# A change to a kernel

A Trainium2 kernel in Tile for eight cores. Each change is traced through the code before it is run; then its result is given, and at the end why.

## The inputs

From the reference program:

~~~python
kernel_name = 'mk_seq_preln_d1_jaxref_r8_a8c573'
_drawn_inputs = setup_float32
def setup_float32(seed: int=0):
    np.random.seed(seed)
    _w = jnp.asarray
    def _L0_attn_setup():
        import jax, jax.numpy as jnp
        import numpy as np
        B, T, E, H = (2, 256, 128, 16)
        D = E // H
        key = jax.random.key(0)
        k = jax.random.split(key, 6)
        return {'x': jax.random.normal(k[0], (B, T, E), dtype=jnp.float32), 'w_att_val': jax.random.normal(k[1], (H, D, D), dtype=jnp.float32) * (6.0 / D) ** 0.5, 'wv_w': jax.random.normal(k[2], (E, E), dtype=jnp.float32) * E ** (-0.5), 'wv_b': jnp.zeros((E,), dtype=jnp.float32), 'out_w': jax.random.normal(k[3], (E, E), dtype=jnp.float32) * E ** (-0.5), 'out_b': jnp.zeros((E,), dtype=jnp.float32)}
    _L0_attn_in = _L0_attn_setup()
    def _L0_ffn_setup():
        import jax, jax.numpy as jnp
        import numpy as np
        B, T, C, E, K, CAP, H = (8, 256, 128, 8, 2, 512, 512)
        key = jax.random.key(0)
        ks = jax.random.split(key, 6)
        s = 0.02
        return {'x': jax.random.normal(ks[0], (B, T, C), jnp.float32), 'rw1': s * jax.random.normal(ks[1], (C, H), jnp.float32), 'rb1': jnp.zeros((H,), jnp.float32), 'rw2': s * jax.random.normal(ks[2], (H, E), jnp.float32), 'rb2': jnp.zeros((E,), jnp.float32), 'ew1': s * jax.random.normal(ks[3], (E, C, H), jnp.float32), 'eb1': jnp.zeros((E, H), jnp.float32), 'ew2': s * jax.random.normal(ks[4], (E, H, C), jnp.float32), 'eb2': jnp.zeros((E, C), jnp.float32)}
    _L0_ffn_in = _L0_ffn_setup()
    _d = {'L0_attn_x': _L0_attn_in['x'], 'L0_attn_w_att_val': _L0_attn_in['w_att_val'], 'L0_attn_wv_w': _L0_attn_in['wv_w'], 'L0_attn_wv_b': _L0_attn_in['wv_b'], 'L0_attn_out_w': _L0_attn_in['out_w'], 'L0_attn_out_b': _L0_attn_in['out_b'], 'L0_ffn_rw1': _L0_ffn_in['rw1'], 'L0_ffn_rb1': _L0_ffn_in['rb1'], 'L0_ffn_rw2': _L0_ffn_in['rw2'], 'L0_ffn_rb2': _L0_ffn_in['rb2'], 'L0_ffn_ew1': _L0_ffn_in['ew1'], 'L0_ffn_eb1': _L0_ffn_in['eb1'], 'L0_ffn_ew2': _L0_ffn_in['ew2'], 'L0_ffn_eb2': _L0_ffn_in['eb2']}
    _x0 = _d['L0_attn_x']
    _d['L0_attn_x'] = jax.random.normal(jax.random.fold_in(jax.random.key(0), 1), (8, 512, 128), dtype=_x0.dtype)
    del _x0
    return _d
def setup_float32(seed=0):
    import zlib
    import numpy as np
    out = dict(_drawn_inputs(seed))
    spreads = {'L0_attn_wv_b': (0.0, 0.1),
     'L0_attn_out_b': (0.0, 0.1),
     'L0_ffn_rb1': (0.0, 0.1),
     'L0_ffn_rb2': (0.0, 0.1),
     'L0_ffn_eb1': (0.0, 0.757),
     'L0_ffn_eb2': (0.0, 0.1)}
    factors = {'L0_ffn_ew1': 2.693}
    for name, (base, spread) in spreads.items():
        noise = np.random.default_rng([zlib.crc32(name.encode()), seed]).standard_normal(out[name].shape)
        drawn = base * np.exp(spread * noise) if base else spread * noise
        out[name] = jnp.asarray(drawn.astype(out[name].dtype))
    for name, factor in factors.items():
        out[name] = (out[name] * factor).astype(out[name].dtype)
    return out
def setup_inputs():
    return {k: jnp.asarray(v).astype(jnp.bfloat16) for k, v in setup_float32(0).items()}
~~~

## The kernel

This version passes the check below.

~~~python
import numpy as np
import ml_dtypes
import concourse.bass as bass
import concourse.tile as tile
from concourse import mybir
from concourse.replica_groups import get_dma_mask_from_physical
from concourse.libnrt import CoreAddress, logical_to_physical_core_id
BF = mybir.dt.bfloat16
F32 = mybir.dt.float32
AF = mybir.ActivationFunctionType
OP = mybir.AluOpType
PSUM = bass.MemoryType.PSUM
def input_shard_spec():
    return {"L0_attn_x": (("core_a", "core_b", "hbm"), None, None)}
def kernel(tc, ins, outs):
    nc = tc.nc
    out = outs[0]
    x_d = ins["L0_attn_x"]
    NCH, NH, D, E, NE, HID = 4, 16, 8, 128, 8, 512
    cmat = np.zeros((128, 256), np.float32)
    cmat[:, 0:128] = np.eye(128)
    cmat[:, 128:256] = np.triu(np.ones((128, 128)), 1)
    cmat_d = nc.inline_tensor(cmat.astype(ml_dtypes.bfloat16), name="cmat")
    rk = np.zeros((8, 8, 128), np.float32)
    for p in range(8):
        rk[p, :p, :] = 1.0
    rk_d = nc.inline_tensor(rk, name="rankmask")
    with (
        tc.tile_pool(name="const", bufs=1) as cp,
        tc.tile_pool(name="pp", bufs=3) as pp,
        tc.tile_pool(name="wk", bufs=2) as wk,
        tc.tile_pool(name="sc", bufs=2, space=PSUM) as scp,
        tc.tile_pool(name="zp", bufs=2, space=PSUM) as zp,
        tc.tile_pool(name="mp", bufs=1, space=PSUM) as mp,
        tc.tile_pool(name="op", bufs=1, space=PSUM) as op_,
    ):
        xt = cp.tile([128, NCH, E], BF, name="xt")
        nc.sync.dma_start(out=xt[:], in_=x_d.rearrange("b (p c) e -> p (b c) e", c=NCH))
        cm = cp.tile([128, 256], BF, name="cm")
        nc.sync.dma_start(out=cm[:], in_=cmat_d[:])
        ident, tri = cm[:, 0:128], cm[:, 128:256]
        wbd = cp.tile([128, 4, 128], BF, name="wbd")
        nc.gpsimd.memset(wbd[:], 0.0)
        watt = ins["L0_attn_w_att_val"].rearrange("(g j) d e -> j d g e", j=4)
        for j in range(4):
            nc.sync.dma_start(out=wbd[32 * j:32 * j + 8, :, 32 * j:32 * j + 8], in_=watt[j])
        wvn = cp.tile([128, 128], BF, name="wvn")
        nc.sync.dma_start(out=wvn[:], in_=ins["L0_attn_wv_w"][:, :])
        won = cp.tile([128, 128], BF, name="won")
        nc.sync.dma_start(out=won[:], in_=ins["L0_attn_out_w"][:, :])
        wvb = cp.tile([128, 1], BF, name="wvb")
        nc.sync.dma_start(out=wvb[:], in_=ins["L0_attn_wv_b"].rearrange("(p o) -> p o", o=1))
        rows = cp.tile([1, 128 + 8], BF, name="rows")
        nc.sync.dma_start(out=rows[:, 0:128], in_=ins["L0_attn_out_b"].rearrange("(o e) -> o e", o=1))
        nc.sync.dma_start(out=rows[:, 128:136], in_=ins["L0_ffn_rb2"].rearrange("(o e) -> o e", o=1))
        outb, rb2 = rows[:, 0:128], rows[:, 128:136]
        wraw = cp.tile([128, 9, HID], BF, name="wraw")
        wlast = cp.tile([128, 9, HID], BF, name="wlast")
        w1 = cp.tile([128, 9, HID], BF, name="w1")
        w2 = cp.tile([128, NE, 4, E], BF, name="w2")
        rw2 = cp.tile([128, 4, NE], BF, name="rw2")
        b2b = cp.tile([128, NE, E], BF, name="b2b")
        rw1_d, ew1_d = ins["L0_ffn_rw1"], ins["L0_ffn_ew1"]
        nc.gpsimd.dma_start(out=wraw[:, 0, :], in_=rw1_d[:, :])
        nc.gpsimd.dma_start(out=wlast[:, 0, :], in_=rw1_d[127:128, :].broadcast_to([128, HID]))
        nc.gpsimd.dma_start(out=wraw[:, 1:9, :], in_=ew1_d.rearrange("e c h -> c e h"))
        nc.gpsimd.dma_start(
            out=wlast[:, 1:9, :],
            in_=ew1_d[:, 127:128, :].rearrange("e c h -> c e h").broadcast_to([128, NE, HID]),
        )
        nc.gpsimd.dma_start(out=rw2[:], in_=ins["L0_ffn_rw2"].rearrange("(j p) e -> p j e", p=128))
        nc.gpsimd.dma_start(out=w2[:], in_=ins["L0_ffn_ew2"].rearrange("e (j p) c -> p e j c", p=128))
        nc.gpsimd.dma_start(
            out=b2b[:],
            in_=ins["L0_ffn_eb2"].rearrange("(o e) c -> o e c", o=1).broadcast_to([128, NE, E]),
        )
        pid = nc.sync.partition_id()
        rmask = cp.tile([8, 128], F32, name="rmask")
        nc.sync.dma_start(out=rmask[:], in_=rk_d[bass.ds(pid, 1)].rearrange("o r m -> (o r) m"))
        cnt_sb = cp.tile([1, 8], F32, name="cnt_sb")
        cnt_all = cp.tile([8, 8], F32, name="cnt_all")
        mine = cp.tile([128, NCH, E], BF, name="mine")
        fin = cp.tile([128, 8, NCH * E], BF, name="fin")
        nc.vector.memset(fin[:].bitcast(mybir.dt.uint32), 0)
        ones_row = cp.tile([1, 128], BF, name="ones_row")
        nc.vector.memset(ones_row[:], 1.0)
        ones_col = cp.tile([128, 1], BF, name="ones_col")
        nc.vector.memset(ones_col[:], 1.0)
        eps = cp.tile([128, 1], F32, name="eps")
        nc.vector.memset(eps[:], 1e-5)
        groups = [list(range(8))]
        with tc.collective(replica_groups=groups, sems=2, shared_outs=[cnt_all[:], fin[:]]) as cc:
            s_cnt, s_fin = cc.sems
            xpad = cp.tile([128, NCH, NH, 32], BF, name="xpad")
            nc.gpsimd.memset(xpad[:].bitcast(mybir.dt.uint32), 0)
            nc.gpsimd.memset(xpad[:, :, :, 8:9], 1.0)
            st = wk.tile([128, NCH, 6], F32, name="st")
            mv = wk.tile([128, NCH, 2], F32, name="mv")
            for c in range(NCH):
                nc.vector.bn_stats(out=st[:, c, :], in_=xt[:, c, :])
            for c in range(NCH):
                nc.vector.bn_aggr(out=mv[:, c, :], in_=st[:, c, :])
            lnv = wk.tile([128, NCH], F32, name="lnv")
            rstd = wk.tile([128, NCH], F32, name="rstd")
            nc.scalar.preload_act_table_set("natural_log_exp_and_others")
            nc.scalar.activation(lnv[:], mv[:, :, 1], AF.Ln, bias=eps[:])
            nc.scalar.activation(rstd[:], lnv[:], AF.Exp, scale=-0.5)
            for c in range(NCH):
                nc.vector.tensor_scalar(
                    out=xpad[:, c, :, 0:8],
                    in0=xt[:, c, :].rearrange("p (h d) -> p h d", d=8),
                    scalar1=mv[:, c, 0:1], scalar2=rstd[:, c:c + 1],
                    op0=OP.subtract, op1=OP.mult,
                )
            xg = cp.tile([128, 4, 512], BF, name="xg")
            xw = cp.tile([128, 4, 512], BF, name="xw")
            scale = 1.0 / float(np.sqrt(8.0))
            def make_group(g):
                t = zp.tile([128, 512], BF, name="z")
                for c in range(NCH):
                    nc.tensor.transpose(t[:, 128 * c:128 * c + 128], xpad[:, c, 4 * g:4 * g + 4, :], ident)
                nc.vector.tensor_copy(out=xg[:, g, :], in_=t[:])
                t2 = zp.tile([128, 512], F32, name="z")
                nc.tensor.matmul(t2[:], lhsT=wbd[:, g, :], rhs=xg[:, g, :], start=True, stop=True)
                if g == 0:
                    nc.scalar.activation(xw[:, g, :], t2[:], AF.Copy, scale=scale)
                else:
                    nc.vector.tensor_scalar(out=xw[:, g, :], in0=t2[:], scalar1=scale, scalar2=None, op0=OP.mult)
            wvT = cp.tile([128, 128], BF, name="wvT")
            woT = cp.tile([128, 128], BF, name="woT")
            xT = cp.tile([128, 512], BF, name="xT")
            vaug = cp.tile([128, NCH, NH, 9], BF, name="vaug")
            xres = cp.tile([128, NCH, E], F32, name="xres")
            nc.gpsimd.memset(vaug[:, :, :, 8:9], 1.0)
            make_group(0)
            t = zp.tile([128, 256], BF, name="z")
            nc.tensor.transpose(t[:, 0:128], wvn[:], ident)
            nc.tensor.transpose(t[:, 128:256], won[:], ident)
            nc.vector.tensor_copy(out=wvT[:], in_=t[:, 0:128])
            nc.vector.tensor_copy(out=woT[:], in_=t[:, 128:256])
            t = zp.tile([128, 512], BF, name="z")
            xn = cp.tile([128, NCH, 128], BF, name="xn")
            nc.gpsimd.tensor_copy(out=xn[:].rearrange("p c (h d) -> p (c h) d", d=8), in_=xpad[:, :, :, 0:8].rearrange("p c h d -> p (c h) d"))
            for c in range(NCH):
                nc.tensor.transpose(t[:, 128 * c:128 * c + 128], xn[:, c, :], ident)
            nc.vector.tensor_copy(out=xT[:], in_=t[:])
            t = zp.tile([128, NCH, NH, 8], F32, name="z")
            for c in range(NCH):
                nc.tensor.matmul(t[:, c, :, :], lhsT=xT[:, 128 * c:128 * c + 128], rhs=wvT[:], start=True, stop=True)
            nc.vector.tensor_copy(out=vaug[:, :, :, 0:8], in_=t[:])
            for g in range(1, 4):
                make_group(g)
            t = zp.tile([128, 128], F32, name="z")
            nc.tensor.matmul(t[:], lhsT=wvb[:].broadcast_to([128, 128]), rhs=woT[:], start=True, stop=False)
            nc.tensor.matmul(t[:], lhsT=ones_row[:], rhs=outb, start=False, stop=True)
            cb = cp.tile([128, 128], F32, name="cb")
            nc.vector.tensor_copy(out=cb[:], in_=t[:])
            for c in range(NCH):
                nc.gpsimd.tensor_tensor(out=xres[:, c, :], in0=xt[:, c, :], in1=cb[:], op=OP.add)
            for i in range(9):
                nc.gpsimd.tensor_tensor(out=w1[:, i, :], in0=wraw[:, i, :], in1=wlast[:, i, :], op=OP.subtract)
            nc.gpsimd.dma_start(out=w1[127:128, 0, :], in_=ins["L0_ffn_rb1"].rearrange("(o h) -> o h", o=1))
            nc.gpsimd.dma_start(out=w1[127:128, 1:9, :], in_=ins["L0_ffn_eb1"].rearrange("(o e) h -> o e h", o=1))
            x1 = cp.tile([128, NCH, E], F32, name="x1")
            x2T = cp.tile([128, NCH, 128], BF, name="x2T")
            yall = cp.tile([128, NCH, NE, E], BF, name="yall")
            mask = cp.tile([128, NCH, NE], BF, name="mask")
            gate = cp.tile([128, NCH, NE], F32, name="gate")
            x2 = [cp.tile([128, 128], BF, name=f"x2_{i}") for i in range(2)]
            for i in range(2):
                nc.gpsimd.memset(x2[i][:, 127:128], 1.0)
            ops_ = {}
            def scores(c, u):
                g, q = divmod(u, 2)
                ps = scp.tile([128, 2, 4, 128], F32, name="s")
                for s in range(4):
                    for jj in range(2):
                        r0 = 32 * (2 * q + jj)
                        nc.tensor.matmul(
                            ps[:, jj, s, :],
                            lhsT=xg[r0:r0 + 9, g, 128 * s:128 * s + 128],
                            rhs=xw[r0:r0 + 9, g, 128 * c:128 * c + 128],
                            start=True, stop=True,
                        )
                pt = pp.tile([128, 2, 4, 128], BF, name="p")
                nc.scalar.activation(pt[:], ps[:], AF.Exp)
                return pt
            def pv(c, u, pt):
                if u == 0:
                    ops_[c] = op_.tile([128, NH, 9], F32, name="o")
                for jj in range(2):
                    h = 2 * u + jj
                    for s in range(4):
                        nc.tensor.matmul(
                            ops_[c][:, h, :], lhsT=pt[:, jj, s, :], rhs=vaug[:, s, h, :],
                            start=(s == 0), stop=(s == 3),
                        )
            def post(c):
                o = ops_[c]
                rz = wk.tile([128, NH, 1], F32, name="rz")
                nc.vector.reciprocal(out=rz[:], in_=o[:, :, 8:9])
                on = wk.tile([128, NH, 8], BF, name="on")
                nc.vector.tensor_tensor(out=on[:], in0=o[:, :, 0:8], in1=rz[:].broadcast_to([128, NH, 8]), op=OP.mult)
                t = zp.tile([128, 128], BF, name="z")
                nc.tensor.transpose(t[:], on[:].rearrange("p h d -> p (h d)"), ident)
                oT = wk.tile([128, 128], BF, name="oT")
                nc.vector.tensor_copy(out=oT[:], in_=t[:])
                t = zp.tile([128, 128], F32, name="z")
                nc.tensor.matmul(t[:], lhsT=oT[:], rhs=woT[:], start=True, stop=True)
                nc.vector.tensor_tensor(out=x1[:, c, :], in0=t[:], in1=xres[:, c, :], op=OP.add)
                st2 = wk.tile([128, 6], F32, name="st2")
                mv2 = wk.tile([128, 2], F32, name="mv2")
                nc.vector.bn_stats(out=st2[:], in_=x1[:, c, :])
                nc.vector.bn_aggr(out=mv2[:], in_=st2[:])
                l2 = wk.tile([128, 1], F32, name="l2")
                r2 = wk.tile([128, 1], F32, name="r2")
                nc.scalar.activation(l2[:], mv2[:, 1:2], AF.Ln, bias=eps[:])
                nc.scalar.activation(r2[:], l2[:], AF.Exp, scale=-0.5)
                xx = x2[c % 2]
                nc.vector.tensor_scalar(
                    out=xx[:, 0:127], in0=x1[:, c, 0:127], scalar1=mv2[:, 0:1], scalar2=r2[:],
                    op0=OP.subtract, op1=OP.mult,
                )
                t = zp.tile([128, 128], BF, name="z")
                nc.tensor.transpose(t[:], xx[:], ident)
                nc.vector.tensor_copy(out=x2T[:, c, :], in_=t[:])
                z = zp.tile([128, 4, 128], F32, name="z")
                for j in range(4):
                    nc.tensor.matmul(z[:, j, :], lhsT=w1[:, 0, 128 * j:128 * j + 128], rhs=x2T[:, c, :], start=True, stop=True)
                hr = wk.tile([128, 4, 128], BF, name="hr")
                nc.vector.tensor_scalar(out=hr[:], in0=z[:], scalar1=0.0, scalar2=None, op0=OP.max)
                lg = zp.tile([128, 8], F32, name="z")
                for j in range(4):
                    nc.tensor.matmul(lg[:], lhsT=hr[:, j, :], rhs=rw2[:, j, :], start=(j == 0), stop=False)
                nc.tensor.matmul(lg[:], lhsT=ones_row[:], rhs=rb2, start=False, stop=True)
                ls = wk.tile([128, 8], F32, name="ls")
                nc.vector.tensor_copy(out=ls[:], in_=lg[:])
                mx = wk.tile([128, 8], F32, name="mx")
                nc.vector.max(out=mx[:], in_=ls[:])
                nc.vector.tensor_scalar(out=mask[:, c, :], in0=ls[:], scalar1=mx[:, 1:2], scalar2=None, op0=OP.is_ge)
                ng = wk.tile([128, 1], F32, name="ng")
                nc.vector.tensor_scalar(out=ng[:], in0=mx[:, 0:1], scalar1=-1.0, scalar2=None, op0=OP.mult)
                ex = wk.tile([128, 8], F32, name="ex")
                nc.scalar.activation(ex[:], ls[:], AF.Exp, bias=ng[:])
                eg = wk.tile([128, 8], F32, name="eg")
                sm = wk.tile([128, 1], F32, name="sm")
                nc.vector.scalar_tensor_tensor(
                    out=eg[:], in0=ls[:], scalar=mx[:, 1:2], in1=ex[:], op0=OP.is_ge, op1=OP.mult, accum_out=sm[:],
                )
                rs = wk.tile([128, 1], F32, name="rs")
                nc.vector.reciprocal(out=rs[:], in_=sm[:])
                nc.vector.tensor_scalar(out=gate[:, c, :], in0=eg[:], scalar1=rs[:], scalar2=None, op0=OP.mult)
            ys = {}
            def ffn(c, e, tail):
                z = zp.tile([128, 4, 128], F32, name="z")
                for j in range(4):
                    nc.tensor.matmul(z[:, j, :], lhsT=w1[:, 1 + e, 128 * j:128 * j + 128], rhs=x2T[:, c, :], start=True, stop=True)
                hh = pp.tile([128, 4, 128], BF, name="h")
                if tail and e % 2 == 0:
                    nc.scalar.activation(hh[:], z[:], AF.Relu)
                else:
                    nc.vector.tensor_scalar(out=hh[:], in0=z[:], scalar1=0.0, scalar2=None, op0=OP.max)
                if e % 4 == 0:
                    ys[c] = mp.tile([128, 4, E], F32, name="m")
                for j in range(4):
                    nc.tensor.matmul(ys[c][:, e % 4, :], lhsT=hh[:, j, :], rhs=w2[:, e, j, :], start=(j == 0), stop=(j == 3))
                if e % 4 == 3:
                    nc.vector.tensor_tensor(out=yall[:, c, e - 3:e + 1, :], in0=ys[c][:], in1=b2b[:, e - 3:e + 1, :], op=OP.add)
            prev = None
            for c in range(NCH):
                for u in range(8):
                    pt = scores(c, u)
                    if prev is not None:
                        pv(*prev)
                        if prev[1] == 7:
                            post(prev[0])
                    prev = (c, u, pt)
                    k = 8 * c + u - 11
                    if 0 <= k:
                        ffn(k // 8, k % 8, False)
            pv(*prev)
            post(3)
            cps = zp.tile([1, 8], F32, name="z")
            for c in range(NCH):
                nc.tensor.matmul(cps[:], lhsT=ones_col[:], rhs=mask[:, c, :], start=(c == 0), stop=(c == 3))
            nc.vector.tensor_copy(out=cnt_sb[:], in_=cps[:])
            inc = cc.remote_dma_broadcast_einops(cnt_all[:], cnt_sb[:], remote_sem=s_cnt, repeat="R p c -> S (R p) c")
            cc.wait_inc(s_cnt, inc, acquire=[cnt_all[:]])
            for k in range(21, 32):
                ffn(k // 8, k % 8, True)
            po = op_.tile([128, NCH, NE], F32, name="o")
            for cq in range(NCH):
                nc.tensor.matmul(
                    po[:], lhsT=tri, rhs=mask[:, cq:cq + 1, :].broadcast_to([128, NCH, NE]), start=(cq == 0), stop=False,
                )
            for cq in range(NCH):
                for c in range(cq + 1, NCH):
                    nc.tensor.matmul(po[:, c, :], lhsT=ident, rhs=mask[:, cq, :], start=False, stop=False)
            for c in range(NCH):
                nc.tensor.matmul(po[:, c, :], lhsT=rmask[:], rhs=cnt_all[:], start=False, stop=(c == 3))
            gk = wk.tile([128, NCH, NE], F32, name="gk")
            nc.vector.scalar_tensor_tensor(out=gk[:], in0=po[:], scalar=512.0, in1=gate[:], op0=OP.is_lt, op1=OP.mult)
            for c in range(NCH):
                acc = wk.tile([128, E], F32, name="acc")
                nc.vector.scalar_tensor_tensor(
                    out=acc[:], in0=yall[:, c, 0, :], scalar=gk[:, c, 0:1], in1=x1[:, c, :], op0=OP.mult, op1=OP.add)
                for e in range(1, NE):
                    last = e == NE - 1
                    nxt = mine[:, c, :] if last else wk.tile([128, E], F32, name="acc")[:]
                    nc.vector.scalar_tensor_tensor(
                        out=nxt, in0=yall[:, c, e, :], scalar=gk[:, c, e:e + 1], in1=acc[:] if e == 1 else cur,
                        op0=OP.mult, op1=OP.add)
                    cur = nxt
            for arm in tc.SwitchCoreId([mybir.EngineType.Pool], n=128):
                r = arm.logical % 8
                if r == 0:
                    total = 0
                    for q in range(1, 8):
                        sender = logical_to_physical_core_id(arm.logical + q, 0)
                        total += bin(get_dma_mask_from_physical(sender, arm.pa.phys)).count("1")
                    cc.wait_inc(s_fin, total, acquire=[fin[:]])
                else:
                    tgt = CoreAddress.from_physical(logical_to_physical_core_id(arm.logical - r, 0))
                    tp = logical_to_physical_core_id(arm.logical - r, 0)
                    cc.remote_dma(
                        fin[:, r, :], mine[:].rearrange("p c e -> p (c e)"), remote_sem=s_fin,
                        pid=tgt.pnc, routing_id=tgt.rid,
                        dma_engine_mask=get_dma_mask_from_physical(arm.pa.phys, tp),
                    )
            ov = out.rearrange("b (p c) e -> p b (c e)", c=NCH)
            nc.sync.dma_start(out=ov[:, 0, :], in_=mine[:].rearrange("p c e -> p (c e)"))
            nc.sync.dma_start(out=ov[:, 1:8, :], in_=fin[:, 1:8, :])
~~~

## The check

Each version is built for the chip and then run in the instruction-level simulator with its race detector on. The run must end, and the outputs must be finite and agree with the reference within bounds. A version can fail by a data race, a semaphore race, a deadlock, NaN or inf, wrong values, a read of memory that it has not written, or a refusal by the build. The simulator fills memory that was never written with NaN and refuses most reads of bytes that still belong to an earlier tile. Tile gives a tile its slot at its first write; tiles of one tag take their slots in the order in which the code first writes them, while other ready work may be reordered; a deadlock over slots is found when the kernel is built.

## Change 1, to the kernel above

~~~diff
--- before.py
+++ after.py
@@ -17,14 +17,17 @@
     out = outs[0]
     x_d = ins["L0_attn_x"]
     NCH, NH, D, E, NE, HID = 4, 16, 8, 128, 8, 512
-    cmat = np.zeros((128, 256), np.float32)
+    cmat = np.zeros((128, 272), np.float32)
     cmat[:, 0:128] = np.eye(128)
     cmat[:, 128:256] = np.triu(np.ones((128, 128)), 1)
+    cmat[np.arange(128), 256 + np.arange(128) // 8] = 1.0
     cmat_d = nc.inline_tensor(cmat.astype(ml_dtypes.bfloat16), name="cmat")
     rk = np.zeros((8, 8, 128), np.float32)
     for p in range(8):
         rk[p, :p, :] = 1.0
     rk_d = nc.inline_tensor(rk, name="rankmask")
+    SCALE = 1.0 / float(np.sqrt(8.0))
+    groups = [list(range(8))]
     with (
         tc.tile_pool(name="const", bufs=1) as cp,
         tc.tile_pool(name="pp", bufs=3) as pp,
@@ -35,65 +38,74 @@
         tc.tile_pool(name="op", bufs=1, space=PSUM) as op_,
     ):
         xt = cp.tile([128, NCH, E], BF, name="xt")
-        nc.sync.dma_start(out=xt[:], in_=x_d.rearrange("b (p c) e -> p (b c) e", c=NCH))
-        cm = cp.tile([128, 256], BF, name="cm")
-        nc.sync.dma_start(out=cm[:], in_=cmat_d[:])
-        ident, tri = cm[:, 0:128], cm[:, 128:256]
-        wbd = cp.tile([128, 4, 128], BF, name="wbd")
-        nc.gpsimd.memset(wbd[:], 0.0)
-        watt = ins["L0_attn_w_att_val"].rearrange("(g j) d e -> j d g e", j=4)
-        for j in range(4):
-            nc.sync.dma_start(out=wbd[32 * j:32 * j + 8, :, 32 * j:32 * j + 8], in_=watt[j])
+        cm = cp.tile([128, 272], BF, name="cm")
+        watt = cp.tile([128, 8], BF, name="watt")
         wvn = cp.tile([128, 128], BF, name="wvn")
-        nc.sync.dma_start(out=wvn[:], in_=ins["L0_attn_wv_w"][:, :])
         won = cp.tile([128, 128], BF, name="won")
-        nc.sync.dma_start(out=won[:], in_=ins["L0_attn_out_w"][:, :])
         wvb = cp.tile([128, 1], BF, name="wvb")
-        nc.sync.dma_start(out=wvb[:], in_=ins["L0_attn_wv_b"].rearrange("(p o) -> p o", o=1))
-        rows = cp.tile([1, 128 + 8], BF, name="rows")
-        nc.sync.dma_start(out=rows[:, 0:128], in_=ins["L0_attn_out_b"].rearrange("(o e) -> o e", o=1))
-        nc.sync.dma_start(out=rows[:, 128:136], in_=ins["L0_ffn_rb2"].rearrange("(o e) -> o e", o=1))
-        outb, rb2 = rows[:, 0:128], rows[:, 128:136]
+        outb = cp.tile([1, 128], BF, name="outb")
+        rb2b = cp.tile([128, NE], BF, name="rb2b")
         wraw = cp.tile([128, 9, HID], BF, name="wraw")
         wlast = cp.tile([128, 9, HID], BF, name="wlast")
         w1 = cp.tile([128, 9, HID], BF, name="w1")
         w2 = cp.tile([128, NE, 4, E], BF, name="w2")
         rw2 = cp.tile([128, 4, NE], BF, name="rw2")
         b2b = cp.tile([128, NE, E], BF, name="b2b")
+        rmask = cp.tile([8, 128], F32, name="rmask")
+        ident, tri, hmask = cm[:, 0:128], cm[:, 128:256], cm[:, 256:272]
         rw1_d, ew1_d = ins["L0_ffn_rw1"], ins["L0_ffn_ew1"]
-        nc.gpsimd.dma_start(out=wraw[:, 0, :], in_=rw1_d[:, :])
-        nc.gpsimd.dma_start(out=wlast[:, 0, :], in_=rw1_d[127:128, :].broadcast_to([128, HID]))
-        nc.gpsimd.dma_start(out=wraw[:, 1:9, :], in_=ew1_d.rearrange("e c h -> c e h"))
-        nc.gpsimd.dma_start(
+        nc.sync.dma_start(out=xt[:], in_=x_d.rearrange("b (p c) e -> p (b c) e", c=NCH))
+        nc.scalar.dma_start(out=cm[:], in_=cmat_d[:])
+        nc.scalar.dma_start(out=watt[:], in_=ins["L0_attn_w_att_val"].rearrange("h d e -> (h d) e"))
+        nc.sync.dma_start(out=wvn[:], in_=ins["L0_attn_wv_w"][:, :])
+        nc.sync.dma_start(out=won[:], in_=ins["L0_attn_out_w"][:, :])
+        nc.sync.dma_start(out=wraw[:, 0, :], in_=rw1_d[:, :])
+        nc.sync.dma_start(out=wlast[:, 0, :], in_=rw1_d[127:128, :].broadcast_to([128, HID]))
+        nc.sync.dma_start(out=wvb[:], in_=ins["L0_attn_wv_b"].rearrange("(p o) -> p o", o=1))
+        nc.sync.dma_start(out=outb[:], in_=ins["L0_attn_out_b"].rearrange("(o e) -> o e", o=1))
+        nc.sync.dma_start(out=wraw[:, 1:9, :], in_=ew1_d.rearrange("e c h -> c e h"))
+        nc.sync.dma_start(
             out=wlast[:, 1:9, :],
             in_=ew1_d[:, 127:128, :].rearrange("e c h -> c e h").broadcast_to([128, NE, HID]),
         )
-        nc.gpsimd.dma_start(out=rw2[:], in_=ins["L0_ffn_rw2"].rearrange("(j p) e -> p j e", p=128))
-        nc.gpsimd.dma_start(out=w2[:], in_=ins["L0_ffn_ew2"].rearrange("e (j p) c -> p e j c", p=128))
-        nc.gpsimd.dma_start(
+        nc.sync.dma_start(out=rw2[:], in_=ins["L0_ffn_rw2"].rearrange("(j p) e -> p j e", p=128))
+        nc.sync.dma_start(
+            out=rb2b[:], in_=ins["L0_ffn_rb2"].rearrange("(o e) -> o e", o=1).broadcast_to([128, NE]))
+        nc.sync.dma_start(out=w2[:], in_=ins["L0_ffn_ew2"].rearrange("e (j p) c -> p e j c", p=128))
+        nc.sync.dma_start(
             out=b2b[:],
             in_=ins["L0_ffn_eb2"].rearrange("(o e) c -> o e c", o=1).broadcast_to([128, NE, E]),
         )
         pid = nc.sync.partition_id()
-        rmask = cp.tile([8, 128], F32, name="rmask")
         nc.sync.dma_start(out=rmask[:], in_=rk_d[bass.ds(pid, 1)].rearrange("o r m -> (o r) m"))
         cnt_sb = cp.tile([1, 8], F32, name="cnt_sb")
         cnt_all = cp.tile([8, 8], F32, name="cnt_all")
         mine = cp.tile([128, NCH, E], BF, name="mine")
         fin = cp.tile([128, 8, NCH * E], BF, name="fin")
-        nc.vector.memset(fin[:].bitcast(mybir.dt.uint32), 0)
         ones_row = cp.tile([1, 128], BF, name="ones_row")
+        ones_col = cp.tile([128, 1], BF, name="ones_col")
+        eps = cp.tile([128, 1], F32, name="eps")
+        vaug = cp.tile([128, NCH, NH, 9], BF, name="vaug")
+        xh = [cp.tile([128, 512], BF, name=f"xh{i}") for i in range(2)]
+        xwd = cp.tile([128, NH, 512], BF, name="xwd")
+        wvh = [cp.tile([128, 128], BF, name=f"wvh{i}") for i in range(2)]
+        half = [slice(0, 64), slice(64, 128)]
+        x2 = [cp.tile([128, 128], BF, name=f"x2_{i}") for i in range(2)]
+        nc.vector.memset(eps[:], 1e-5)
+        for i in range(2):
+            nc.vector.memset(xh[i][half[1 - i], :], 1.0)
+            nc.vector.memset(wvh[i][half[1 - i], :], 0.0)
         nc.vector.memset(ones_row[:], 1.0)
-        ones_col = cp.tile([128, 1], BF, name="ones_col")
         nc.vector.memset(ones_col[:], 1.0)
-        eps = cp.tile([128, 1], F32, name="eps")
-        nc.vector.memset(eps[:], 1e-5)
-        groups = [list(range(8))]
-        with tc.collective(replica_groups=groups, sems=2, shared_outs=[cnt_all[:], fin[:]]) as cc:
+        for i in range(2):
+            nc.gpsimd.memset(xwd[half[1 - i], 8 * i:8 * i + 8, :].bitcast(mybir.dt.uint32), 0)
+        nc.gpsimd.memset(vaug[:, :, :, 8:9], 1.0)
+        for i in range(2):
+            nc.gpsimd.memset(x2[i][:, 127:128], 1.0)
+        nc.gpsimd.memset(fin[:].bitcast(mybir.dt.uint32), 0)
+        nc.scalar.preload_act_table_set("natural_log_exp_and_others")
+        with tc.collective(replica_groups=groups, sems=2, shared_outs=[cnt_all[:], fin[:]]) as cc, tc.manual_schedule():
             s_cnt, s_fin = cc.sems
-            xpad = cp.tile([128, NCH, NH, 32], BF, name="xpad")
-            nc.gpsimd.memset(xpad[:].bitcast(mybir.dt.uint32), 0)
-            nc.gpsimd.memset(xpad[:, :, :, 8:9], 1.0)
             st = wk.tile([128, NCH, 6], F32, name="st")
             mv = wk.tile([128, NCH, 2], F32, name="mv")
             for c in range(NCH):
@@ -102,92 +114,92 @@
                 nc.vector.bn_aggr(out=mv[:, c, :], in_=st[:, c, :])
             lnv = wk.tile([128, NCH], F32, name="lnv")
             rstd = wk.tile([128, NCH], F32, name="rstd")
-            nc.scalar.preload_act_table_set("natural_log_exp_and_others")
             nc.scalar.activation(lnv[:], mv[:, :, 1], AF.Ln, bias=eps[:])
             nc.scalar.activation(rstd[:], lnv[:], AF.Exp, scale=-0.5)
+            wbd = cp.tile([128, NH, 8], BF, name="wbd")
+            nc.vector.tensor_tensor(
+                out=wbd[:], in0=watt[:].unsqueeze(1).broadcast_to([128, NH, 8]),
+                in1=hmask.unsqueeze(2).broadcast_to([128, NH, 8]), op=OP.mult)
+            hmf = cp.tile([128, NH], F32, name="hmf")
+            nc.vector.tensor_copy(out=hmf[:], in_=hmask)
+            xn = cp.tile([128, NCH, E], BF, name="xn")
             for c in range(NCH):
                 nc.vector.tensor_scalar(
-                    out=xpad[:, c, :, 0:8],
-                    in0=xt[:, c, :].rearrange("p (h d) -> p h d", d=8),
-                    scalar1=mv[:, c, 0:1], scalar2=rstd[:, c:c + 1],
+                    out=xn[:, c, :], in0=xt[:, c, :], scalar1=mv[:, c, 0:1], scalar2=rstd[:, c:c + 1],
                     op0=OP.subtract, op1=OP.mult,
                 )
-            xg = cp.tile([128, 4, 512], BF, name="xg")
-            xw = cp.tile([128, 4, 512], BF, name="xw")
-            scale = 1.0 / float(np.sqrt(8.0))
-            def make_group(g):
-                t = zp.tile([128, 512], BF, name="z")
+            t = zp.tile([128, 512], BF, name="z")
+            for c in range(NCH):
+                nc.tensor.transpose(t[:, 128 * c:128 * c + 128], xn[:, c, :], ident)
+            nc.vector.tensor_copy(out=xh[0][half[0], :], in_=t[half[0], :])
+            nc.scalar.activation(xh[1][half[1], :], t[half[1], :], AF.Copy)
+            t = zp.tile([128, 512], F32, name="z")
+            wb2 = wbd[:].rearrange("p h e -> p (h e)")
+            for i in range(2):
+                nc.tensor.matmul(t[half[i], :], lhsT=wb2[:, half[i]], rhs=xh[i][:], start=True, stop=True)
+            xw = cp.tile([128, 512], BF, name="xw")
+            nc.vector.tensor_copy(out=xw[half[0], :], in_=t[half[0], :])
+            nc.scalar.activation(xw[half[1], :], t[half[1], :], AF.Copy)
+            def spread(h):
+                hf = half[h // 8]
+                nc.vector.tensor_scalar(
+                    out=xwd[hf, h, :], in0=xw[hf, :], scalar1=hmf[hf, h:h + 1], scalar2=None, op0=OP.mult)
+            woT = cp.tile([128, 128], BF, name="woT")
+            xres = cp.tile([128, NCH, E], F32, name="xres")
+            cb = cp.tile([128, 128], F32, name="cb")
+            def setup_v():
+                t = zp.tile([128, 256], BF, name="z")
+                nc.tensor.transpose(t[:, 0:128], wvn[:], ident)
+                nc.tensor.transpose(t[:, 128:256], won[:], ident)
+                for i in range(2):
+                    nc.vector.tensor_copy(out=wvh[i][half[i], :], in_=t[half[i], 0:128])
+                nc.vector.tensor_copy(out=woT[:], in_=t[:, 128:256])
+                t = zp.tile([128, NCH, NH, 8], F32, name="z")
                 for c in range(NCH):
-                    nc.tensor.transpose(t[:, 128 * c:128 * c + 128], xpad[:, c, 4 * g:4 * g + 4, :], ident)
-                nc.vector.tensor_copy(out=xg[:, g, :], in_=t[:])
-                t2 = zp.tile([128, 512], F32, name="z")
-                nc.tensor.matmul(t2[:], lhsT=wbd[:, g, :], rhs=xg[:, g, :], start=True, stop=True)
-                if g == 0:
-                    nc.scalar.activation(xw[:, g, :], t2[:], AF.Copy, scale=scale)
-                else:
-                    nc.vector.tensor_scalar(out=xw[:, g, :], in0=t2[:], scalar1=scale, scalar2=None, op0=OP.mult)
-            wvT = cp.tile([128, 128], BF, name="wvT")
-            woT = cp.tile([128, 128], BF, name="woT")
-            xT = cp.tile([128, 512], BF, name="xT")
-            vaug = cp.tile([128, NCH, NH, 9], BF, name="vaug")
-            xres = cp.tile([128, NCH, E], F32, name="xres")
-            nc.gpsimd.memset(vaug[:, :, :, 8:9], 1.0)
-            make_group(0)
-            t = zp.tile([128, 256], BF, name="z")
-            nc.tensor.transpose(t[:, 0:128], wvn[:], ident)
-            nc.tensor.transpose(t[:, 128:256], won[:], ident)
-            nc.vector.tensor_copy(out=wvT[:], in_=t[:, 0:128])
-            nc.vector.tensor_copy(out=woT[:], in_=t[:, 128:256])
-            t = zp.tile([128, 512], BF, name="z")
-            xn = cp.tile([128, NCH, 128], BF, name="xn")
-            nc.gpsimd.tensor_copy(out=xn[:].rearrange("p c (h d) -> p (c h) d", d=8), in_=xpad[:, :, :, 0:8].rearrange("p c h d -> p (c h) d"))
-            for c in range(NCH):
-                nc.tensor.transpose(t[:, 128 * c:128 * c + 128], xn[:, c, :], ident)
-            nc.vector.tensor_copy(out=xT[:], in_=t[:])
-            t = zp.tile([128, NCH, NH, 8], F32, name="z")
-            for c in range(NCH):
-                nc.tensor.matmul(t[:, c, :, :], lhsT=xT[:, 128 * c:128 * c + 128], rhs=wvT[:], start=True, stop=True)
-            nc.vector.tensor_copy(out=vaug[:, :, :, 0:8], in_=t[:])
-            for g in range(1, 4):
-                make_group(g)
-            t = zp.tile([128, 128], F32, name="z")
-            nc.tensor.matmul(t[:], lhsT=wvb[:].broadcast_to([128, 128]), rhs=woT[:], start=True, stop=False)
-            nc.tensor.matmul(t[:], lhsT=ones_row[:], rhs=outb, start=False, stop=True)
-            cb = cp.tile([128, 128], F32, name="cb")
-            nc.vector.tensor_copy(out=cb[:], in_=t[:])
-            for c in range(NCH):
-                nc.gpsimd.tensor_tensor(out=xres[:, c, :], in0=xt[:, c, :], in1=cb[:], op=OP.add)
-            for i in range(9):
-                nc.gpsimd.tensor_tensor(out=w1[:, i, :], in0=wraw[:, i, :], in1=wlast[:, i, :], op=OP.subtract)
-            nc.gpsimd.dma_start(out=w1[127:128, 0, :], in_=ins["L0_ffn_rb1"].rearrange("(o h) -> o h", o=1))
-            nc.gpsimd.dma_start(out=w1[127:128, 1:9, :], in_=ins["L0_ffn_eb1"].rearrange("(o e) h -> o e h", o=1))
+                    for i in range(2):
+                        nc.tensor.matmul(
+                            t[:, c, :, :], lhsT=xh[i][:, 128 * c:128 * c + 128], rhs=wvh[i][:],
+                            start=(i == 0), stop=(i == 1))
+                nc.vector.tensor_copy(out=vaug[:, :, :, 0:8], in_=t[:])
+            def setup_res():
+                t = zp.tile([128, 128], F32, name="z")
+                nc.tensor.matmul(t[:], lhsT=wvb[:].broadcast_to([128, 128]), rhs=woT[:], start=True, stop=False)
+                nc.tensor.matmul(t[:], lhsT=ones_row[:], rhs=outb[:], start=False, stop=True)
+                nc.vector.tensor_copy(out=cb[:], in_=t[:])
+                for c in range(NCH):
+                    nc.gpsimd.tensor_tensor(out=xres[:, c, :], in0=xt[:, c, :], in1=cb[:], op=OP.add)
+            def fold():
+                nc.gpsimd.tensor_tensor(out=w1[:, 0, :], in0=wraw[:, 0, :], in1=wlast[:, 0, :], op=OP.subtract)
+                nc.sync.dma_start(out=w1[127:128, 0, :], in_=ins["L0_ffn_rb1"].rearrange("(o h) -> o h", o=1))
+                for i in range(1, 9):
+                    nc.gpsimd.tensor_tensor(out=w1[:, i, :], in0=wraw[:, i, :], in1=wlast[:, i, :], op=OP.subtract)
+                nc.sync.dma_start(out=w1[127:128, 1:9, :], in_=ins["L0_ffn_eb1"].rearrange("(o e) h -> o e h", o=1))
             x1 = cp.tile([128, NCH, E], F32, name="x1")
             x2T = cp.tile([128, NCH, 128], BF, name="x2T")
             yall = cp.tile([128, NCH, NE, E], BF, name="yall")
             mask = cp.tile([128, NCH, NE], BF, name="mask")
             gate = cp.tile([128, NCH, NE], F32, name="gate")
-            x2 = [cp.tile([128, 128], BF, name=f"x2_{i}") for i in range(2)]
-            for i in range(2):
-                nc.gpsimd.memset(x2[i][:, 127:128], 1.0)
-            ops_ = {}
-            def scores(c, u):
-                g, q = divmod(u, 2)
-                ps = scp.tile([128, 2, 4, 128], F32, name="s")
-                for s in range(4):
-                    for jj in range(2):
-                        r0 = 32 * (2 * q + jj)
+            ops_, pss, pts = {}, {}, {}
+            def scores(k):
+                c, u = divmod(k, 8)
+                ps = pss[k] = scp.tile([128, 2, 4, 128], F32, name="s")
+                for jj in range(2):
+                    h = 2 * u + jj
+                    for s in range(4):
                         nc.tensor.matmul(
                             ps[:, jj, s, :],
-                            lhsT=xg[r0:r0 + 9, g, 128 * s:128 * s + 128],
-                            rhs=xw[r0:r0 + 9, g, 128 * c:128 * c + 128],
+                            lhsT=xh[h // 8][:, 128 * s:128 * s + 128],
+                            rhs=xwd[:, h, 128 * c:128 * c + 128],
                             start=True, stop=True,
                         )
-                pt = pp.tile([128, 2, 4, 128], BF, name="p")
-                nc.scalar.activation(pt[:], ps[:], AF.Exp)
-                return pt
-            def pv(c, u, pt):
+            def expo(k):
+                pt = pts[k] = pp.tile([128, 2, 4, 128], BF, name="p")
+                nc.scalar.activation(pt[:], pss.pop(k)[:], AF.Exp, scale=SCALE)
+            def pv(k):
+                c, u = divmod(k, 8)
                 if u == 0:
                     ops_[c] = op_.tile([128, NH, 9], F32, name="o")
+                pt = pts.pop(k)
                 for jj in range(2):
                     h = 2 * u + jj
                     for s in range(4):
@@ -195,16 +207,18 @@
                             ops_[c][:, h, :], lhsT=pt[:, jj, s, :], rhs=vaug[:, s, h, :],
                             start=(s == 0), stop=(s == 3),
                         )
-            def post(c):
+            def post(c, last):
                 o = ops_[c]
                 rz = wk.tile([128, NH, 1], F32, name="rz")
                 nc.vector.reciprocal(out=rz[:], in_=o[:, :, 8:9])
                 on = wk.tile([128, NH, 8], BF, name="on")
                 nc.vector.tensor_tensor(out=on[:], in0=o[:, :, 0:8], in1=rz[:].broadcast_to([128, NH, 8]), op=OP.mult)
+                yield
                 t = zp.tile([128, 128], BF, name="z")
                 nc.tensor.transpose(t[:], on[:].rearrange("p h d -> p (h d)"), ident)
                 oT = wk.tile([128, 128], BF, name="oT")
                 nc.vector.tensor_copy(out=oT[:], in_=t[:])
+                yield
                 t = zp.tile([128, 128], F32, name="z")
                 nc.tensor.matmul(t[:], lhsT=oT[:], rhs=woT[:], start=True, stop=True)
                 nc.vector.tensor_tensor(out=x1[:, c, :], in0=t[:], in1=xres[:, c, :], op=OP.add)
@@ -212,6 +226,7 @@
                 mv2 = wk.tile([128, 2], F32, name="mv2")
                 nc.vector.bn_stats(out=st2[:], in_=x1[:, c, :])
                 nc.vector.bn_aggr(out=mv2[:], in_=st2[:])
+                yield
                 l2 = wk.tile([128, 1], F32, name="l2")
                 r2 = wk.tile([128, 1], F32, name="r2")
                 nc.scalar.activation(l2[:], mv2[:, 1:2], AF.Ln, bias=eps[:])
@@ -221,27 +236,30 @@
                     out=xx[:, 0:127], in0=x1[:, c, 0:127], scalar1=mv2[:, 0:1], scalar2=r2[:],
                     op0=OP.subtract, op1=OP.mult,
                 )
+                yield
                 t = zp.tile([128, 128], BF, name="z")
                 nc.tensor.transpose(t[:], xx[:], ident)
                 nc.vector.tensor_copy(out=x2T[:, c, :], in_=t[:])
+                yield
                 z = zp.tile([128, 4, 128], F32, name="z")
                 for j in range(4):
                     nc.tensor.matmul(z[:, j, :], lhsT=w1[:, 0, 128 * j:128 * j + 128], rhs=x2T[:, c, :], start=True, stop=True)
                 hr = wk.tile([128, 4, 128], BF, name="hr")
                 nc.vector.tensor_scalar(out=hr[:], in0=z[:], scalar1=0.0, scalar2=None, op0=OP.max)
+                yield
                 lg = zp.tile([128, 8], F32, name="z")
                 for j in range(4):
-                    nc.tensor.matmul(lg[:], lhsT=hr[:, j, :], rhs=rw2[:, j, :], start=(j == 0), stop=False)
-                nc.tensor.matmul(lg[:], lhsT=ones_row[:], rhs=rb2, start=False, stop=True)
+                    nc.tensor.matmul(lg[:], lhsT=hr[:, j, :], rhs=rw2[:, j, :], start=(j == 0), stop=(j == 3))
                 ls = wk.tile([128, 8], F32, name="ls")
-                nc.vector.tensor_copy(out=ls[:], in_=lg[:])
+                nc.vector.tensor_tensor(out=ls[:], in0=lg[:], in1=rb2b[:], op=OP.add)
                 mx = wk.tile([128, 8], F32, name="mx")
                 nc.vector.max(out=mx[:], in_=ls[:])
                 nc.vector.tensor_scalar(out=mask[:, c, :], in0=ls[:], scalar1=mx[:, 1:2], scalar2=None, op0=OP.is_ge)
-                ng = wk.tile([128, 1], F32, name="ng")
-                nc.vector.tensor_scalar(out=ng[:], in0=mx[:, 0:1], scalar1=-1.0, scalar2=None, op0=OP.mult)
+                df = wk.tile([128, 8], F32, name="df")
+                nc.gpsimd.tensor_scalar(out=df[:], in0=ls[:], scalar1=mx[:, 0:1], scalar2=None, op0=OP.subtract)
+                yield
                 ex = wk.tile([128, 8], F32, name="ex")
-                nc.scalar.activation(ex[:], ls[:], AF.Exp, bias=ng[:])
+                nc.scalar.activation(ex[:], df[:], AF.Exp)
                 eg = wk.tile([128, 8], F32, name="eg")
                 sm = wk.tile([128, 1], F32, name="sm")
                 nc.vector.scalar_tensor_tensor(
@@ -249,45 +267,83 @@
                 )
                 rs = wk.tile([128, 1], F32, name="rs")
                 nc.vector.reciprocal(out=rs[:], in_=sm[:])
-                nc.vector.tensor_scalar(out=gate[:, c, :], in0=eg[:], scalar1=rs[:], scalar2=None, op0=OP.mult)
-            ys = {}
-            def ffn(c, e, tail):
+                nc.gpsimd.tensor_scalar(out=gate[:, c, :], in0=eg[:], scalar1=rs[:], scalar2=None, op0=OP.mult)
+            hhs, ys = {}, {}
+            def l1(i, act):
+                c, e = divmod(i, 8)
                 z = zp.tile([128, 4, 128], F32, name="z")
                 for j in range(4):
                     nc.tensor.matmul(z[:, j, :], lhsT=w1[:, 1 + e, 128 * j:128 * j + 128], rhs=x2T[:, c, :], start=True, stop=True)
-                hh = pp.tile([128, 4, 128], BF, name="h")
-                if tail and e % 2 == 0:
+                hh = hhs[i] = pp.tile([128, 4, 128], BF, name="h")
+                if act:
                     nc.scalar.activation(hh[:], z[:], AF.Relu)
                 else:
                     nc.vector.tensor_scalar(out=hh[:], in0=z[:], scalar1=0.0, scalar2=None, op0=OP.max)
+            def l2(i):
+                c, e = divmod(i, 8)
                 if e % 4 == 0:
                     ys[c] = mp.tile([128, 4, E], F32, name="m")
+                hh = hhs.pop(i)
                 for j in range(4):
                     nc.tensor.matmul(ys[c][:, e % 4, :], lhsT=hh[:, j, :], rhs=w2[:, e, j, :], start=(j == 0), stop=(j == 3))
                 if e % 4 == 3:
                     nc.vector.tensor_tensor(out=yall[:, c, e - 3:e + 1, :], in0=ys[c][:], in1=b2b[:, e - 3:e + 1, :], op=OP.add)
-            prev = None
-            for c in range(NCH):
-                for u in range(8):
-                    pt = scores(c, u)
-                    if prev is not None:
-                        pv(*prev)
-                        if prev[1] == 7:
-                            post(prev[0])
-                    prev = (c, u, pt)
-                    k = 8 * c + u - 11
-                    if 0 <= k:
-                        ffn(k // 8, k % 8, False)
-            pv(*prev)
-            post(3)
+            spread(0)
+            spread(1)
+            scores(0)
+            expo(0)
+            spread(2)
+            spread(3)
+            scores(1)
+            setup_v()
+            fold()
+            gen = None
+            nf = 0
+            for k in range(32):
+                if gen is not None:
+                    next(gen, None)
+                if k + 1 < 32:
+                    expo(k + 1)
+                if k + 2 < 32:
+                    if k + 2 < 8:
+                        spread(2 * k + 4)
+                        spread(2 * k + 5)
+                    scores(k + 2)
+                if k == 1:
+                    setup_res()
+                pv(k)
+                if k % 8 == 7:
+                    gen = post(k // 8, k == 31)
+                    next(gen)
+                if k >= 13:
+                    if nf > 0:
+                        l2(nf - 1)
+                    if (nf // 8) * 8 + 13 <= k:
+                        l1(nf, False)
+                        nf += 1
+            done = False
+            while not done:
+                l2(nf - 1)
+                if nf < 24:
+                    l1(nf, nf % 2 == 0)
+                    nf += 1
+                else:
+                    nf += 1
+                    break
+                done = next(gen, "end") == "end"
+            for _ in gen:
+                pass
             cps = zp.tile([1, 8], F32, name="z")
             for c in range(NCH):
                 nc.tensor.matmul(cps[:], lhsT=ones_col[:], rhs=mask[:, c, :], start=(c == 0), stop=(c == 3))
             nc.vector.tensor_copy(out=cnt_sb[:], in_=cps[:])
             inc = cc.remote_dma_broadcast_einops(cnt_all[:], cnt_sb[:], remote_sem=s_cnt, repeat="R p c -> S (R p) c")
             cc.wait_inc(s_cnt, inc, acquire=[cnt_all[:]])
-            for k in range(21, 32):
-                ffn(k // 8, k % 8, True)
+            l1(24, True)
+            for i in range(25, 32):
+                l1(i, i % 2 == 0)
+                l2(i - 1)
+            l2(31)
             po = op_.tile([128, NCH, NE], F32, name="o")
             for cq in range(NCH):
                 nc.tensor.matmul(
~~~

### Trace

1. The diff, in order.
 - `cmat` grows to 272 columns, with a head mask in 256..271. `SCALE` and `groups` move up.
 - Loads move from gpsimd to the sync queue, and `cm` and `watt` load on the scalar queue. `watt` is now [128, 8], `rows` splits into `outb` and `rb2b`, and `fin` is cleared by gpsimd.
 - New tiles: `xh[2]`, `xwd`, `wvh[2]`, `hmf`, and `wbd` as [128, 16, 8]. `xpad`, `xg`, `xT` and `wvT` go.
 - `tc.manual_schedule()` joins the collective.
 - The scale moves from `xw` into the Exp.
 - `post` becomes a generator, `ffn` splits into `l1` and `l2`, and the main loop is rewritten with tags s, p, o, z, h, m.
 - `df` and `gate` go to gpsimd, and the router bias is added on VectorE.

2. Head mask and projection. `cmat[np.arange(128), 256 + np.arange(128) // 8] = 1.0` sets column h for partitions 8h..8h+7. `wbd[p, h, e] = watt[p, e] * hmask[p, h]`, where `watt` row 8h+d is W[h, d, :]. Column 8h+e of `wb2` is therefore non-zero only on head h's rows. For `half[0]` (columns 0..63) those rows are 0..63, and `xh[0]` carries ones in rows 64..127. Do the ones leak in? They multiply exact zeros of `wbd`. The second half mirrors this, so `xw` row 8h+e is the sum over d of W[h,d,e]·x, as before.

3. The two outputs `t[half[i], :]` start at partitions 0 and 64 with M=64. Both use `start=True` in one bank. The Trainium skill's PSUM page says a first matmul clears bits only in the quadrants it writes; these are quadrants 0-1 and 2-3. Each group is a single matmul, so no partial sum can be lost.

4. Is all of `xwd` written before `scores`? The memset clears `half[1 - i]` for heads 8i..8i+7; `spread(h)` writes `half[h // 8]`, all 512 columns. Head 0 gets rows 64..127 from memset and 0..63 from spread. Head 15 gets the reverse. Heads 0..3 are spread before the loop. At k=0 heads 4 and 5 precede `scores(2)`, whose heads are 4 and 5. At k=5 heads 14 and 15 precede `scores(7)`. `scores(8)` reuses head 0. No head is read unwritten. Multiplying by `hmf` leaves just eight live rows in `half[h // 8]`, and the ones in `xh` meet the zeros that the memset wrote in the other half.

5. Old scores used nine rows, including a ones row. The old `wbd` column 32j+8 was zero, so that row added zero; dropping it changes nothing. Scaling in `AF.Exp, scale=SCALE` gives exp(score/√8); only the rounding point moves.

6. Values: `wvh[i][half[i], :]` receives the transposed weights and its other half is memset to 0. Two accumulating matmuls per c, `start=(i == 0)` then `stop=(i == 1)`, run one after the other. The next c's first matmul clears the bank's bits after the previous group ended, which costs nothing. The ones column of `vaug` is still set by gpsimd.

7. Removed `rows`: `outb[:]` is [1,128] and loaded; `rb2b` is broadcast to 128 partitions and added to `lg` on VectorE with only one PSUM input. `stop=(j == 3)` closes the group. The result equals the old ones-row matmul.

8. gpsimd work: `df` reads `ls` and `mx`, `gate` reads `eg` and `rs`, and both write SBUF. None touches PSUM. exp(ls − max) is the same quantity as before.

9. Does manual order drop an FFN item? `l2(nf - 1)` pops `hhs`, so a trip without `l1` would pop twice. At k=13, nf=0: `l1(0)`. At k=14: `l2(0)`, `l1(1)`. Throughout, nf = k−13 and (nf//8)*8 + 13 ≤ k holds. At k=21: `l2(7)`, `l1(8)`. At k=31: `l2(17)`, `l1(18)`, nf=19. No missed trip exists.

10. Does `x2T` precede `l1`? `post(0)` runs its first segment at k=7, then one per trip: transpose 8, x1 9, x2 10, `x2T` 11, `hr` 12, mask 13, gate 14. `l1(0)` is at 13. For c=2 the start is k=23, `x2T` at 27 and `l1(16)` at 29. At k=15 the exhausted generator returns None before replacement.

11. Tail: `l2(18)`, `l1(19)`, segment 1, and so on to `l2(22)`, `l1(23)`, segment 5, nf=24. Then `l2(23)` and break; `for _ in gen` runs mask and gate for c=3. `l1(24)` follows, pairs `l1(i)`, `l2(i-1)` to 31, then `l2(31)`. All 32 run once. Inside `post` the name `l2` is a local tile and does not shadow the function outside.

12. Slot cycles under fixed order:
 - s (2): `scores(k+2)` needs `expo(k)`, issued a trip earlier.
 - p (3): `expo(k+1)` needs `pv(k-2)`, earlier.
 - o (1): `pv(8)` needs the reads `rz` and `on`, issued by `next(gen)` at k=7.
 - m (1): item 4's tile needs the add after item 3, earlier.
 - h (3): `l1(26)` needs `l2(23)`, earlier.
 - z (2): each reader is emitted right after its writer.
 
 Every wait points back in program order, and no cycle forms. PSUM banks stay 4+2+1+1 = 8.

13. `w1`: gpsimd subtracts, then sync writes row 127. Moving the DMA to sync removes queue adjacency, but Tile tracks the overlapping writes and the PE reads. The sync queue's wait delays only the output stores. `xres` comes at k=1, well ahead of its use at k=9.

14. Collective: does clearing `fin` on gpsimd race with remote writes? The memset stands before the collective that lists `fin[:]` in `shared_outs`, and it is a tracked access like the old one. How the entry signal waits is not printed. The count broadcast and `wait_inc` keep their order, after all four masks. Whether `manual_schedule` limits the core switch is not printed either.

15. Vector operands pair equal start partitions: `xw[hf, :]` with `hmf[hf, h:h + 1]`. Moved loads neither cast nor accumulate, so HWDGE suits them. SBUF growth is about 16 KiB for `xwd`, less about 12 KiB removed.

16. Weighing: no fault was found. The riskiest access is the full-height contraction of `xh`, with its ones, against `xwd`; the memset of `half[1 - i]` and the `hmf` multiply close it. The residual risk lies in unseen rules of the manual schedule and a routing tie shifted by rounding. The forecast is that the version should pass.

Verdict before the run: it passes the check (chance of passing: 82 in 100).

### Result

The version passed the check.

## Why change 1 passed

A near version read memory that it had not written, or went out of bounds:

~~~text
concourse.bass_interp.WorkerFailure: Worker process crashed during simulation: 2 (exit code 1), 3 (exit code 1), 4 (exit code 1), 5 (exit code 1), 6 (exit code 1), 7 (exit code 1)
Worker 2 raised RuntimeError: Attempt to read data for sbuf tensor fin_151 (id: 24) accessed memory that's uninitialized
(The other workers' errors are in this exception's `raised`, and on stderr.)
~~~

From that version to this one:

~~~diff
--- before.py
+++ after.py
@@ -103,4 +103,5 @@
         for i in range(2):
             nc.gpsimd.memset(x2[i][:, 127:128], 1.0)
+        nc.gpsimd.memset(fin[:].bitcast(mybir.dt.uint32), 0)
         nc.scalar.preload_act_table_set("natural_log_exp_and_others")
         with tc.collective(replica_groups=groups, sems=2, shared_outs=[cnt_all[:], fin[:]]) as cc, tc.manual_schedule():
~~~

The place most easily broken is `fin`. On the core with `r == 0` each peer's push lands in `fin[:, r, :]`, with the peer's own `r`, and `cc.wait_inc(s_fin, total, acquire=[fin[:]])` covers the read. Every other core only sends, yet all eight run `nc.sync.dma_start(out=ov[:, 1:8, :], in_=fin[:, 1:8, :])`, because that store stands after the arms. There nobody pushes, so the only writer of those bytes is `nc.gpsimd.memset(fin[:].bitcast(mybir.dt.uint32), 0)`.

The change removes the VectorE memset of `fin` and puts this gpsimd one before the collective. The near version lacked it and stopped with "sbuf tensor fin_151 ... accessed memory that's uninitialized"; workers 2 to 7 are listed as crashed. Only worker 2's error is printed; that store is the only instruction in the printed code that reads `fin`. Worker 8 only sends too and is not in the list; the message does not say why. The rule comes from the check: never-written memory may as a rule not be read.

On the receiver, the memset is a tracked write placed ahead of the collective that lists `fin[:]` in `shared_outs`. The run with the race detector passed. The other large risk, `xwd`, is fully written: the memset fills `half[1 - i]` and `spread(h)` fills `half[h // 8]`.

On a chip. No chip run of this version is shown, and a pass in the simulator leaves that open.

The trace in hindsight. The forecast was right, but step 14 only partly met the deciding place: it asked whether the memset races with remote writes, and did not ask who else writes `fin` on the sending cores, where the memset is the sole writer.

Step 13 says "The sync queue's wait delays only the output stores", which is false: `nc.sync.dma_start(out=w1[127:128, 1:9, :]` is also issued on sync in `fold()`, behind the load into `w1[127:128, 0, :]`, so that second load waits too.

Steps 3, 4, 9, 10 and 11 recount correctly, if step 11's segment numbers are read as counting the segments of `post` from 0. Step 14 rested on unprinted lines for the entry signal and the core switch; the passing run leaves neither failing in the simulator.

To carry over. When a change moves or removes the clearing of a buffer that peers fill on one core only, check which cores still read it after the switch and who wrote it there.
